# A change to a kernel

A Trainium2 kernel in raw Bass. Each change is traced through the code before it is run; then its result is given, and at the end why.

## The inputs

From the reference program:

~~~python
kernel_name = 'mk_prb_d1_jaxref_r4_a898a2'
~~~

The reference program's inputs, by name, type and shape:

~~~text
L0_attn_x: float32 [2, 1024, 1024]
L0_attn_wq: float32 [1024, 1024]
L0_attn_wk: float32 [1024, 1024]
L0_attn_wv: float32 [1024, 1024]
L0_attn_wo: float32 [1024, 1024]
L0_ffn_W_q: int32 [524288]
L0_ffn_scale: float32 [16384]
L0_ffn_zero: float32 [16384]
~~~

## The kernel

This version passes the check below. Parts that the changes do not touch are left out, as marked.

~~~python
from contextlib import ExitStack
import concourse.bass as bass
from concourse import mybir
F32 = mybir.dt.float32
F16 = mybir.dt.float16
I32 = mybir.dt.int32
ALU = mybir.AluOpType
ACT = mybir.ActivationFunctionType
AX = mybir.AxisListType
RMAX = bass.bass_isa.ReduceOp.max
P = 128
B, S, D = 2, 1024, 1024
H, HD = 32, 32
TOK = B * S
IC = D // P
TT = TOK // P
QT = S // P
PAIRS = B * H
GROUP = 64
NG = D // GROUP
VW = 2 * HD + 1
# ... lines 22 to 29 left out
BLOCKS = [(j, t) for j in KEY_ORDER for t in range(j, QT)]
SLOT = {jt: n for n, jt in enumerate(BLOCKS)}
UNIT = 4
UNITS = len(BLOCKS) // UNIT
CHUNK = 3
CHUNKS = UNITS // CHUNK
CW = CHUNK * UNIT * P
DIAGONALS = [[(0, 8, 2)], [(15, 1, 1), (16, 6, 2)], [(24, 8, 2), (29, 1, 1)]]
SEGMENTS = [(t, 0, 512, False) for t in range(4, QT)] + \
           [(t, 0, (t + 1) * P, True) for t in range(4)] + \
           [(t, 512, (t - 3) * P, True) for t in range(4, QT)]
NSEG = len(SEGMENTS)
# ... lines 42 to 50 left out
def wait(eng, sem, value):
    if isinstance(value, int) and value <= 0:
        return
    eng.wait_ge(sem, value)
def held(eng, value):
    return value if isinstance(value, int) else eng.snap(value)
def build(nc, x, wq, wk, wv, wo, w_packed, w_scale, w_zero, cos_t, sin_t, out):
# ... lines 58 to 61 left out
    o_scr = nc.dram_tensor("o_scr", (B * IC, P, 2, S), F16, kind="Internal").ap()
    x_tiles = x.rearrange("b (t p) d -> (b t) p d", p=P)
    out_tiles = out.rearrange("b (t p) d -> (b t) p d", p=P)
    with ExitStack() as whole:
        def sb(ctx, name, shape, dt):
            return ctx.enter_context(nc.sbuf_tensor(name, shape, dt))
        def sem(name):
            return whole.enter_context(nc.semaphore(name))
        banks = [whole.enter_context(nc.psum_tensor(f"bank{i}", [P, 512], F32)) for i in range(8)]
        ident = sb(whole, "ident", [P, P], F16)
# ... lines 72 to 77 left out
        ffn_scale = sb(whole, "ffn_scale", [P, 1], F32)
        xnT_h = sb(whole, "xnT_h", [P, IC, TOK], F16)
        xnT_l = sb(whole, "xnT_l", [P, IC, TOK], F16)
        def pow2_scales(dve, chain, c0, c1):
            cs = slice(c0, c1)
# ... lines 83 to 89 left out
        with step1:
# ... lines 91 to 134 left out
            with nc.Block("norm_v") as block:
                @block.sync
                def _(sp):
# ... lines 138 to 142 left out
                    wait(sp, s_wh, IC)
                    wait(sp, s_wl, IC)
# ... lines 145 to 153 left out
                def _(pool):
                    pool.memset(ident[:], 0.0).then_inc(s_id, 1)
# ... lines 156 to 158 left out
                    for k in range(2):
                        for h in range(GT):
                            pool.memset(v_st[:, k, :, (h + 1) * VW - 1:(h + 1) * VW], 1.0).then_inc(s_id, 1)
# ... lines 162 to 174 left out
                def _(act):
                    act.wait_ge(s_wup, 1)
                    for c in range(IC):
                        act.activation(wv_h[:, c, :], w_raw[:, c, :], ACT.Copy, scale=w_up[:, 2:3]).then_inc(s_wh, 1)
                    def v_high(t):
                        for n in range(2):
# ... lines 181 to 184 left out
                            act.activation(v_st[:, k, 16 * n:16 * n + 16, r * VW:r * VW + HD],
                                           banks[4 + 2 * (t % 2) + n][:].rearrange("p (h d) -> p h d", d=HD),
                                           ACT.Copy, scale=V_SCALE).then_inc(s_vh, 1)
                    for it in range(NT1):
# ... lines 189 to 191 left out
                        for r in range(GT):
# ... lines 193 to 197 left out
                            act.activation(xnT_h[:, :, t * P:(t + 1) * P],
                                           banks[0 + 2 * (t % 2)][:].bitcast(F16).rearrange("p (c s) -> p c s", s=P),
                                           ACT.Copy).then_inc(s_th, 1)
# ... lines 201 to 204 left out
                def _(dve):
                    done = [0]
                    def chain(ins):
                        done[0] += 1
                        ins.then_inc(s_chain, 1)
# ... lines 210 to 215 left out
                    def split_wv():
# ... lines 217 to 220 left out
                        for c in range(IC):
                            dve.wait_ge(s_wh, c + 1)
                            nc.vector.scalar_tensor_tensor(wv_l[:, c, :], w_raw[:, c, :], w_up[:, 2:3], wv_h[:, c, :],
                                                           ALU.mult, ALU.subtract).then_inc(s_wl, 1)
                    def v_low(t):
                        for n in range(2):
                            dve.wait_ge(s_vh, 2 * t + n + 1)
                            k, r = (t // GT) % 2, t % GT
                            nc.vector.scalar_tensor_tensor(
                                v_st[:, k, 16 * n:16 * n + 16, r * VW + HD:r * VW + 2 * HD],
                                banks[4 + 2 * (t % 2) + n][:].rearrange("p (h d) -> p h d", d=HD), V_SCALE,
                                v_st[:, k, 16 * n:16 * n + 16, r * VW:r * VW + HD],
                                ALU.mult, ALU.subtract).then_inc(s_vl, 1)
# ... lines 234 to 241 left out
                    for it in range(NT1):
                        dve.wait_ge(s_x[it % 2], 16 * (it // 2 + 1))
                        for r in range(GT):
                            for k in range(2):
                                ins = nc.vector.bn_stats(stats[:, r, k, :], xt[:, it % 2, r, 512 * k:512 * k + 512])
                        chain(ins)
                        for r in range(GT):
                            ins = nc.vector.bn_aggr(mv[:, r, :], stats[:, r, :, :].rearrange("p a b -> p (a b)"))
                        chain(ins)
# ... lines 251 to 264 left out
                        for r in range(GT):
# ... lines 266 to 270 left out
                            nc.vector.tensor_tensor(xl[:, t % 2], xt[:, it % 2, r], xh[:, t % 2],
                                                    ALU.subtract).then_inc(s_xl, 1)
                            dve.wait_ge(s_tr, 2 * t + 2)
                            nc.vector.tensor_copy(xnT_l[:, :, t * P:(t + 1) * P],
                                                  banks[1 + 2 * (t % 2)][:].bitcast(F16).rearrange("p (c s) -> p c s", s=P)
# ... lines 276 to 281 left out
                    for w in range(3):
                        ins = nc.vector.tensor_reduce(wmx[:, 13 + w:14 + w], wmx[:, 4 * w:4 * w + 4], AX.X, ALU.max)
                    ins.then_inc(s_bgm, 1)
                    dve.wait_ge(s_all4, 1)
                    for src, dst in ((13, 0), (14, 1), (15, 3)):
                        chain(nc.vector.tensor_copy(w_absmax[:, dst:dst + 1], wmx[:, src:src + 1]))
# ... lines 288 to 295 left out
                def _(pe):
                    pe.wait_ge(s_id, 2)
                    def v_product(t):
                        if t == 0:
                            pe.wait_ge(s_wh, IC)
                            pe.wait_ge(s_wl, IC)
                        pe.wait_ge(s_th, t + 1)
                        pe.wait_ge(s_tl, t + 1)
                        for n in range(2):
                            wait(pe, s_vl, 2 * (t - 2) + n + 1)
                            acc = banks[4 + 2 * (t % 2) + n]
                            cols = slice(512 * n, 512 * n + 512)
                            for c in range(IC):
                                hi, lo = xnT_h[:, c, t * P:(t + 1) * P], xnT_l[:, c, t * P:(t + 1) * P]
                                pe.matmul(acc[:], hi, wv_h[:, c, cols], start=(c == 0), stop=False)
                                pe.matmul(acc[:], hi, wv_l[:, c, cols], start=False, stop=False)
                                ins = pe.matmul(acc[:], lo, wv_h[:, c, cols], start=False, stop=(c == IC - 1))
                            ins.then_inc(s_v, 1)
                    for t in range(TT):
                        for part, ready, read, bank in ((xh, s_xh, s_th, 0), (xl, s_xl, s_tl, 1)):
                            pe.wait_ge(ready, t + 1)
                            wait(pe, read, t - 1)
                            dst = banks[bank + 2 * (t % 2)][:].bitcast(F16)
                            for c in range(IC):
                                ins = pe.transpose(dst[:, c * P:(c + 1) * P], part[:, t % 2, c * P:(c + 1) * P], ident[:])
                            ins.then_inc(s_tr, 1)
# ... lines 322 to 325 left out
        with step2:
            HG = 8
            NGRP = H // HG
            raw = sb(step2, "qk_raw", [P, 2, IC, 256], F32)
            wh = sb(step2, "qk_wh", [P, 2, IC, 2, P], F16)
            wl = sb(step2, "qk_wl", [P, 2, IC, 2, P], F16)
# ... lines 332 to 349 left out
            with nc.Block("qk") as block:
                @block.sync
                def _(sp):
# ... lines 353 to 355 left out
                    def load(g):
                        for w in range(2):
                            if not isinstance(g, int) or g > 0:
# ... lines 359 to 363 left out
                def chunk_out(eng, g, w, tc, part, ab, src):
                    scr = q_scr if w == 0 else k_scr
                    dst = scr[tc // 2, :, part, 16 * ab:16 * ab + 16, 512 * (tc % 2):512 * (tc % 2) + 512]
                    return eng.dma_start(dst[bass.ds(g * HG, HG)].rearrange("h i s -> h i s"), src)
                @block.gpsimd
                def _(pool):
                    def group(g):
                        for w in range(2):
                            for tc in range(TC):
# ... lines 373 to 376 left out
                                if m >= 2 or not isinstance(g, int):
                                    wait(pool, s_rl, 2 * (n - 1))
                                nc.gpsimd.tensor_tensor(rot[:, k, 0], prod[:, k, 0], prod[:, k, 1], ALU.subtract).then_inc(s_rot, 1)
# ... lines 380 to 384 left out
                def _(act):
                    def group(g):
                        first = isinstance(g, int)
                        for w in range(2):
                            wait(act, s_raw[w], 16 * (g + 1))
                            if not first:
                                wait(act, s_ps, (g - 1) * CH + (w + 1) * TC)
                            for ab in range(2):
                                act.activation(wh[:, w, :, ab, :], raw[:, w].rearrange("p c (m a) -> p a c m", a=2)[:, ab],
                                               ACT.Copy, scale=w_up[:, w:w + 1]).then_inc(s_qwh, 1)
                        for w in range(2):
                            for tc in range(TC):
# ... lines 397 to 399 left out
                                for ab in range(2):
                                    wait(act, s_rot, 2 * n + ab + 1)
                                    if ab == 0 and (m >= 2 or not first):
                                        wait(act, s_st[k], 64 * (g * (CH // 2) + m // 2))
                                    act.activation(rh[:, k, ab], rot[:, k, ab], ACT.Copy).then_inc(s_rh, 1)
                                wait(act, s_rl, 2 * (n + 1))
                                wait(act, s_rh, 2 * (n + 1))
                                for part, src in ((0, rh), (1, rl)):
                                    for ab in range(2):
                                        chunk_out(act, g, w, tc, part, ab, src[:, k, ab]).then_inc(s_st[k], 16)
# ... lines 410 to 415 left out
                def _(dve):
                    def group(g):
                        first = isinstance(g, int)
                        if first:
                            dve.wait_ge(s_tab, 32)
                        for w in range(2):
                            for ab in range(2):
                                wait(dve, s_qwh, 4 * g + 2 * w + ab + 1)
                                for c4 in range(2):
                                    cs = slice(4 * c4, 4 * c4 + 4)
                                    ins = nc.vector.scalar_tensor_tensor(
                                        wl[:, w, cs, ab, :], raw[:, w, cs].rearrange("p c (m a) -> p a c m", a=2)[:, ab],
                                        w_up[:, w:w + 1], wh[:, w, cs, ab, :], ALU.mult, ALU.subtract)
                            ins.then_inc(s_qwl, 1)
                        def rotate(m):
# ... lines 431 to 433 left out
                            if m >= 2 or not first:
# ... lines 435 to 437 left out
                            even, odd = banks[2 * k][:], banks[2 * k + 1][:]
# ... lines 439 to 442 left out
                        def low(m):
                            k = m % 2
                            n = g * CH + m
                            for ab in range(2):
                                wait(dve, s_rh, 2 * n + ab + 1)
                                nc.vector.tensor_tensor(rl[:, k, ab], rot[:, k, ab], rh[:, k, ab],
                                                        ALU.subtract).then_inc(s_rl, 1)
                        for m in range(CH):
                            rotate(m)
                            if m >= 1:
                                low(m - 1)
                        low(CH - 1)
# ... lines 455 to 458 left out
                def _(pe):
                    def group(g):
                        first = isinstance(g, int)
                        for w in range(2):
                            wait(pe, s_qwh, 4 * g + 2 * w + 2)
                            wait(pe, s_qwl, 2 * g + w + 1)
                            for tc in range(TC):
# ... lines 466 to 468 left out
                                if m >= 2 or not first:
                                    wait(pe, s_pr, n - 1)
                                for ab in range(2):
                                    acc = banks[2 * k + ab]
                                    for c in range(IC):
                                        hi = xnT_h[:, c, 512 * tc:512 * tc + 512]
                                        lo = xnT_l[:, c, 512 * tc:512 * tc + 512]
                                        pe.matmul(acc[:], wh[:, w, c, ab], hi, start=(c == 0), stop=False)
                                        pe.matmul(acc[:], wh[:, w, c, ab], lo, start=False, stop=False)
                                        ins = pe.matmul(acc[:], wl[:, w, c, ab], hi, start=False, stop=(c == IC - 1))
                                ins.then_inc(s_ps, 1)
# ... lines 480 to 482 left out
        step3_to_5(nc, whole, sb, sem, banks, ident, xnT_h, xnT_l, w_absmax, w_up, w_down, pow2_scales,
                   exp_scale, attn_scale, ffn_scale, q_scr, k_scr, v_scr, y_scr, o_scr, x_tiles, out_tiles,
                   wo, w_packed, w_scale, w_zero)
def step3_to_5(nc, whole, sb, sem, banks, ident, xnT_h, xnT_l, w_absmax, w_up, w_down, pow2_scales,
               exp_scale, attn_scale, ffn_scale, q_scr, k_scr, v_scr, y_scr, o_scr, x_tiles, out_tiles,
               wo, w_packed, w_scale, w_zero):
    wfT_h = sb(whole, "wfT_h", [P, IC, D], F16)
    wfT_l = sb(whole, "wfT_l", [P, IC, D], F16)
    step3 = ExitStack()
    with step3:
# ... lines 493 to 513 left out
        with nc.Block("unpack") as block:
# ... lines 515 to 527 left out
            def _(act):
                act.wait_ge(s_fu, 1)
                for t in range(OT):
                    wait(act, s_ft, 2 * (t - 1))
                    act.activation(wf_h[:, t % 2], wf[:, t], ACT.Copy, scale=w_up[:, 4:5]).then_inc(s_fh, 1)
                    act.wait_ge(s_ft, 2 * t + 1)
                    act.activation(wfT_h[:, :, t * P:(t + 1) * P],
                                   banks[2 * (t % 2)][:].bitcast(F16).rearrange("p (c s) -> p c s", s=P),
                                   ACT.Copy).then_inc(s_fth, 1)
            @block.vector
            def _(dve):
                done = [0]
                def chain(ins):
                    done[0] += 1
                    ins.then_inc(s_fc, 1)
                    dve.wait_ge(s_fc, done[0])
                dve.wait_ge(s_zs, 32)
                for t in range(OT):
# ... lines 546 to 553 left out
                    for a in range(2):
                        ins = nc.vector.tensor_tensor(pairs[:, a], nib[:, k, a].rearrange("p (g m) -> p g m", g=NG), zero,
                                                      ALU.subtract)
                    chain(ins)
# ... lines 558 to 563 left out
                nc.vector.tensor_scalar(ffn_scale[:], w_down[:, 4:5], 1.0 / XN_SCALE, None, ALU.mult).then_inc(s_fu, 1)
                for t in range(OT):
                    dve.wait_ge(s_fh, t + 1)
                    wait(dve, s_ft, 2 * (t - 1))
                    nc.vector.scalar_tensor_tensor(wf_l[:, t % 2], wf[:, t], w_up[:, 4:5], wf_h[:, t % 2],
                                                   ALU.mult, ALU.subtract).then_inc(s_fl, 1)
                    dve.wait_ge(s_ft, 2 * t + 2)
                    nc.vector.tensor_copy(wfT_l[:, :, t * P:(t + 1) * P],
                                          banks[1 + 2 * (t % 2)][:].bitcast(F16).rearrange("p (c s) -> p c s", s=P)
                                          ).then_inc(s_ftl, 1)
            @block.tensor
            def _(pe):
                for t in range(OT):
                    for part, ready, read, bank in ((wf_h, s_fh, s_fth, 0), (wf_l, s_fl, s_ftl, 1)):
                        pe.wait_ge(ready, t + 1)
                        wait(pe, read, t - 1)
                        dst = banks[bank + 2 * (t % 2)][:].bitcast(F16)
                        for c in range(IC):
                            ins = pe.transpose(dst[:, c * P:(c + 1) * P], part[:, t % 2, c * P:(c + 1) * P], ident[:])
                        ins.then_inc(s_ft, 1)
    step4 = ExitStack()
    with step4:
        KR = 3 * HD
        q_st = sb(step4, "q_st", [P, 4, S], F16)
        k_st = sb(step4, "k_st", [P, 4, S], F16)
        v_st = sb(step4, "v_in", [P, 4, 2, 4 * VW], F16)
        p32 = sb(step4, "p32", [P, UNITS * 512], F32)
        p_h = sb(step4, "p_h", [P, 2, UNITS * 512], F16)
        p_l = sb(step4, "p_l", [P, 2, UNITS * 512], F16)
        neg_id = sb(step4, "neg_id", [P, P], mybir.dt.bfloat16)
        past = sb(step4, "past", [P, 2, P], mybir.dt.bfloat16)
        mx = sb(step4, "mx", [P, NSEG], F32)
        nm = sb(step4, "nm", [P, 2, QT], F32)
        m_row = sb(step4, "m_row", [P, 2 * QT], F16)
        mT = sb(step4, "mT", [2 * QT, 2, P], F16)
        c32 = sb(step4, "c32", [P, QT, VW], F32)
        rsum = sb(step4, "rsum", [P, QT], F32)
        osum = sb(step4, "osum", [P, QT, HD], F32)
        o32 = sb(step4, "o32", [P, QT, 4, HD], F32)
        o_h = sb(step4, "o_h", [P, QT * P], F16)
        o_l = sb(step4, "o_l", [P, QT * P], F16)
# ... lines 605 to 611 stand in the diff
        s_a = sem("score_segment_ready")
        s_max = sem("segment_max_ready")
        s_mc = sem("max_small_done")
        s_mr = sem("max_columns_ready")
        s_mt = sem("max_transposed")
        s_mcp = sem("max_rows_ready")
        s_b = sem("scoresT_unit_ready")
        s_exp = sem("probs_unit_ready")
        s_hi = sem("probs_high_ready")
        s_lo = sem("probs_low_dve_ready")
        s_lop = sem("probs_low_pool_ready")
        s_pv = sem("pv_tile_ready")
        s_c = sem("pv_half_copied")
        s_nc = sem("norm_small_done")
        s_norm = sem("head_normalised")
        s_oh = sem("o_high_ready")
        s_ol = sem("o_low_ready")
        s_ot = sem("o_transposed")
        s_oth = sem("oT_high_stored")
        s_otl = sem("oT_low_stored")
        s_ow = sem("oT_written")
        s_f = sem("ffn_half_ready")
        s_fe = sem("ffn_half_added")
        s_xf = [sem(f"x_half_loaded{k}") for k in range(2)]
        s_yw = [sem(f"y_half_written{k}") for k in range(2)]
        GROUPS = PAIRS // 4
        def rounds(eng, body):
            body(0, True, False)
            with eng.Fori(1, GROUPS - 1) as i:
                body(i, False, False)
            body(GROUPS - 1, False, True)
        with nc.Block("attention") as block:
            @block.sync
            def _(sp):
                def load_pair(i, j):
                    g, k = i + j // 4, j % 4
                    n = held(sp, 4 * i + j)
                    if not (isinstance(i, int) and n < 4):
                        wait(sp, s_pv, QT * (n - 3))
                    q_all = q_scr.rearrange("b h r d s -> (b h) (r d) s")[bass.ds(n, 1)].rearrange("a r s -> (a r) s")
                    k_all = k_scr.rearrange("b h r d s -> (b h) (r d) s")[bass.ds(n, 1)].rearrange("a r s -> (a r) s")
                    sp.dma_start(q_st[0:2 * HD, k], q_all).then_inc(s_ld[k], 16)
                    sp.dma_start(q_st[2 * HD:KR, k], q_all[0:HD]).then_inc(s_ld[k], 16)
                    sp.dma_start(k_st[0:HD, k], k_all[0:HD]).then_inc(s_ld[k], 16)
                    sp.dma_start(k_st[HD:KR, k], k_all).then_inc(s_ld[k], 16)
                    v_all = v_scr.rearrange("b h t p c -> (b h) t p c")[bass.ds(n, 1)].rearrange("a t p c -> p (a t) c")
                    sp.dma_start(v_st[:, k], v_all).then_inc(s_ld[k], 16)
                def max_rows(i, j):
                    n = 4 * i + j
                    wait(sp, s_mcp, n + 1)
                    for r in range(2):
                        sp.dma_start(q_st[KR + r:KR + r + 1, j % 4, :].rearrange("a (t s) -> a t s", s=P),
                                     mT[r * QT:(r + 1) * QT, j % 2, :]).then_inc(s_mrow[j % 4], 16)
                def ffn_half(i, hf):
                    cs = slice(512 * hf, 512 * hf + 512)
                    last = i if hf == 0 else held(sp, i - 1)
                    nxt = held(sp, last + 1)
                    store = not (isinstance(last, int) and last < 0)
                    load = not (isinstance(nxt, int) and nxt >= GROUPS)
                    if store:
                        wait(sp, s_fe, 2 * last + hf + 1)
                    for what in (("load", "store") if hf == 0 else ("store", "load")):
                        if what == "store" and store:
                            sp.dma_start(y_scr[bass.ds(last, 1), :, cs].rearrange("a p c -> (a p) c"),
                                         y_st[:, cs]).then_inc(s_yw[hf], 16)
                        if what == "load" and load:
                            sp.dma_start(xf[:, cs], x_tiles[bass.ds(nxt, 1), :, cs].rearrange("a p c -> (a p) c")
                                         ).then_inc(s_xf[hf], 16)
                load_pair(0, 0)
                load_pair(0, 1)
                sp.dma_start(xf[:, 0:512], x_tiles[0, :, 0:512]).then_inc(s_xf[0], 16)
                max_rows(0, 0)
                def body(i, first, last):
                    for j in range(4):
                        if not (last and j >= 2):
                            load_pair(i, j + 2)
                        if j == 0:
# ... lines 689 to 697 stand in the diff
                    g = held(sp, g)
                    count = held(sp, g + 1)
                    wait(sp, s_oth, count)
                    wait(sp, s_otl, count)
                    sp.dma_start(o_scr[bass.ds(g, 1)].rearrange("a p r s -> (a p) r s"), oT_s[:]).then_inc(s_ow, 16)
                rounds(sp, body)
                ffn_half(GROUPS, 1)
                store_group(GROUPS - 1)
                sp.wait_ge(s_ow, 16 * GROUPS)
                for hf in range(2):
                    sp.wait_ge(s_yw[hf], 16 * GROUPS)
            @block.gpsimd
            def _(pool):
                pool.memset(neg_id[:], 0.0).then_inc(s_const, 1)
                pool.memset(past[:], MASKED).then_inc(s_const, 1)
                pool.wait_ge(s_const, 2)
                pool.affine_select(out=neg_id[:], in_=neg_id[:], compare_op=ALU.not_equal, fill=-MASKED,
                                   base=0, pattern=[[-1, P]], channel_multiplier=1).then_inc(s_const, 1)
                for side in range(2):
                    sign = 1 - 2 * side
                    pool.affine_select(out=past[:, side], in_=past[:, side], compare_op=ALU.is_gt, fill=0.0, base=0,
# ... lines 719 to 733 stand in the diff
                    n = 4 * i + j
# ... lines 735 to 764 stand in the diff
                            if u % CHUNK == 0:
# ... lines 766 to 772 stand in the diff
                            if c == 0:
# ... lines 774 to 784 stand in the diff
                            exps(u)
# ... lines 786 to 808 stand in the diff
                    wait(dve, s_max, NSEG * (n + 1))
                    nc.vector.tensor_copy(nm[:, 0, 0:4], mx[:, 4:8])
                    nc.vector.tensor_tensor(nm[:, 0, 4:8], mx[:, 0:4], mx[:, 8:12], ALU.max).then_inc(s_mc, 1)
                    wait(dve, s_mc, 3 * n + 1)
                    nc.vector.tensor_scalar(nm[:, 1], nm[:, 0], -MAX_SCALE, None, ALU.mult).then_inc(s_mc, 1)
                    wait(dve, s_mc, 3 * n + 2)
                    wait(dve, s_mt, n)
                    nc.vector.tensor_copy(m_row[:, 0:QT], nm[:, 1]).then_inc(s_mc, 1)
                    wait(dve, s_mc, 3 * n + 3)
                    nc.vector.tensor_tensor(m_row[:, QT:2 * QT], nm[:, 1], m_row[:, 0:QT], ALU.subtract).then_inc(s_mr, 1)
                def low(i, j, c):
                    n = 4 * i + j
                    cs = slice(c * CW, (c + 1) * CW - POOL_W)
                    wait(dve, s_hi, CHUNKS * n + c + 1)
                    nc.vector.tensor_tensor(p_l[:, j % 2, cs], p32[:, cs], p_h[:, j % 2, cs], ALU.subtract).then_inc(s_lo, 1)
                def normalise(i, j):
                    n = 4 * i + j
# ... lines 826 to 849 stand in the diff
                max_columns(0, 0)
# ... lines 851 to 883 stand in the diff
                def segment(i, j, s):
                    n, k = 4 * i + j, j % 4
# ... lines 886 to 903 stand in the diff
                                        q_st[0:KR + 2, k, t * P:(t + tiles) * P], start=True, stop=not diagonal)
# ... lines 905 to 941 stand in the diff
                    if j % 2 == 0:
                        wait(pe, s_fe, 2 * i + hf)
# ... lines 944 to 987 stand in the diff
        wo_h = sb(step5, "wo_h", [P, IC, D], F16)
        wo_l = sb(step5, "wo_l", [P, IC, D], F16)
        y_in = sb(step5, "y_in", [P, 2, D], F32)
        y_out = sb(step5, "y_out", [P, 2, D], F32)
        oT = (xnT_h, xnT_l)
        s_wo = [sem(f"wo_loaded{c}") for c in range(4)]
        s_oT = [sem(f"oT_loaded{c}") for c in range(4)]
        s_woh = sem("wo_high_ready")
        s_wol = sem("wo_low_ready")
        s_y = [sem(f"y_loaded{k}") for k in range(2)]
        s_op = sem("out_product_ready")
        s_add = sem("out_added")
        s_out = [sem(f"out_written{k}") for k in range(2)]
        with nc.Block("project") as block:
            @block.sync
            def _(sp):
                view = wo.rearrange("(c p) n -> p c n", p=P)
                for c in range(4):
                    sp.dma_start(wo_raw[:, 2 * c:2 * c + 2, :], view[:, 2 * c:2 * c + 2, :]).then_inc(s_wo[c], 16)
                for c in range(4):
                    for r in range(2):
                        src = o_scr[IC * (c // 2):IC * (c // 2 + 1), :, r, 512 * (c % 2):512 * (c % 2) + 512]
                        sp.dma_start(oT[r][:, :, 512 * c:512 * c + 512], src.rearrange("c p s -> p c s")).then_inc(s_oT[c], 16)
                for k in range(2):
                    sp.dma_start(y_in[:, k], y_scr[k]).then_inc(s_y[k], 16)
                def body(i, last):
                    for k in range(2):
                        t = held(sp, 2 * i + k)
                        ahead = held(sp, t + 2)
                        wait(sp, s_add, 2 * t + 2)
                        sp.dma_start(out_tiles[bass.ds(t, 1)].rearrange("a p d -> (a p) d"), y_out[:, k]).then_inc(s_out[k], 16)
                        if not last:
                            sp.dma_start(y_in[:, k], y_scr[bass.ds(ahead, 1)].rearrange("a p d -> (a p) d")).then_inc(s_y[k], 16)
# ... lines 1021 to 1026 left out
            def _(act):
                for c in range(IC):
                    act.wait_ge(s_wo[c // 2], 16)
                    act.activation(wo_h[:, c, :], wo_raw[:, c, :], ACT.Copy, scale=w_up[:, 3:4]).then_inc(s_woh, 1)
            @block.vector
            def _(dve):
                for c in range(IC):
                    dve.wait_ge(s_woh, c + 1)
                    nc.vector.scalar_tensor_tensor(wo_l[:, c, :], wo_raw[:, c, :], w_up[:, 3:4], wo_h[:, c, :],
                                                   ALU.mult, ALU.subtract).then_inc(s_wol, 1)
                def body(i, first):
                    for k in range(2):
                        t = 2 * i + k
                        for n in range(2):
                            cs = slice(512 * n, 512 * n + 512)
                            wait(dve, s_op, 2 * t + n + 1)
                            if n == 0:
                                wait(dve, s_y[k], 16 * (i + 1))
                                if not first:
                                    wait(dve, s_out[k], 16 * i)
                            nc.vector.scalar_tensor_tensor(y_out[:, k, cs], banks[2 * k + n][:], attn_scale[:],
                                                           y_in[:, k, cs], ALU.mult, ALU.add).then_inc(s_add, 1)
# ... lines 1049 to 1052 left out
            def _(pe):
                pe.wait_ge(s_woh, IC)
                pe.wait_ge(s_wol, IC)
                for c in range(4):
                    pe.wait_ge(s_oT[c], 32)
                def body(i, first):
                    for k in range(2):
                        t = 2 * i + k
                        for n in range(2):
                            if not first:
                                wait(pe, s_add, 2 * (t - 2) + n + 1)
                            acc = banks[2 * k + n]
                            cs = slice(512 * n, 512 * n + 512)
                            at = bass.ds(t * P, P)
                            for c in range(IC):
                                pe.matmul(acc[:], oT[0][:, c, at], wo_h[:, c, cs], start=(c == 0), stop=False)
                                pe.matmul(acc[:], oT[0][:, c, at], wo_l[:, c, cs], start=False, stop=False)
                                ins = pe.matmul(acc[:], oT[1][:, c, at], wo_h[:, c, cs], start=False, stop=(c == IC - 1))
                            ins.then_inc(s_op, 1)
# ... lines 1072 to 1096 left out
~~~

## The check

Each version is built for the chip and then run in the instruction-level simulator with its race detector on. The run must end, and the outputs must be finite and agree with the reference within bounds. A version can fail by a data race, a semaphore race, a deadlock, NaN or inf, wrong values, a read of memory that it has not written, or a refusal by the build. The simulator fills memory that was never written with NaN and refuses most reads of bytes that still belong to an earlier tile. The race detector takes semaphore waits and drains, with what follows from them, as order. Queue order serves between TensorE's matmuls and transposes, except in the row-tile case below; on another engine it does not order a compute instruction's write after an earlier compute instruction's read, whatever the distance. It also counts as data races, when nothing orders them, two engines on one PSUM bank and 32-partition quadrant, reads included; two matmuls from different row tiles of one tiling mode into one bank and quadrant; and two Pool instructions in which different Q7 cores both read or both write the same 16 partitions, the cores being counted from each operand's start partition. A wait on an engine's compute instruction covers its earlier compute instructions. Most reads of SBUF or PSUM bytes last written under another tensor's name are refused, padding included.

## Change 1, to the kernel above

~~~diff
--- before.py
+++ after.py
@@ -605,7 +605,10 @@
         oT_s = sb(step4, "oT_s", [P, 2, QT * P], F16)
         xf = sb(step4, "xf", [P, D], F32)
         y_st = sb(step4, "y_st", [P, D], F32)
-        POOL_W = 5 * P
+        POOL_W = 8 * P
+        a_bank = [banks[0], banks[1], banks[5]]
+        b_bank = [banks[2], banks[3], banks[7]]
+        turn_bank, ffn_bank = banks[4], banks[6]
         s_ld = [sem(f"qkv_loaded{k}") for k in range(4)]
         s_const = sem("constants_ready")
         s_mrow = [sem(f"max_rows_loaded{k}") for k in range(4)]
@@ -689,9 +692,8 @@
                             ffn_half(i, 1)
                         if j == 2:
                             ffn_half(i, 0)
-                        if j == 2:
-                            if not first:
-                                store_group(i - 1)
+                        if j == 3 and not first:
+                            store_group(i - 1)
                         if not (last and j == 3):
                             max_rows(i, j + 1)
                 def store_group(g):
@@ -719,15 +721,23 @@
                                        pattern=[[sign, P]], channel_multiplier=-sign).then_inc(s_const, 1)
                 pool.wait_ge(s_const, 5)
                 pool.memset(k_st[KR:KR + 2, :, :], 1.0 / MAX_SCALE).then_inc(s_const, 1)
+                def group_low(i):
+                    wait(pool, s_oh, i)
+                    wait(pool, s_ot, 2 * (i - 1))
+                    nc.gpsimd.tensor_tensor(o_l[:], o32[:].rearrange("p t h d -> p (t h d)"), o_h[:],
+                                            ALU.subtract).then_inc(s_ol, 1)
                 def body(i, first, last):
                     for j in range(4):
                         n = 4 * i + j
+                        if j == 1 and not first:
+                            group_low(i)
                         for c in range(CHUNKS):
                             cs = slice((c + 1) * CW - POOL_W, (c + 1) * CW)
                             wait(pool, s_hi, CHUNKS * n + c + 1)
                             nc.gpsimd.tensor_tensor(p_l[:, j % 2, cs], p32[:, cs], p_h[:, j % 2, cs],
                                                     ALU.subtract).then_inc(s_lop, 1)
                 rounds(pool, body)
+                group_low(GROUPS)
             @block.scalar
             def _(act):
                 def copy_rows(i, j):
@@ -735,30 +745,29 @@
                     wait(act, s_mt, n + 1)
                     if not (isinstance(i, int) and n < 2):
                         wait(act, s_mrow[(j - 2) % 4], 32 * (i + (j - 2) // 4 + 1))
-                    act.activation(mT[:, j % 2, :], banks[7][0:2 * QT].bitcast(F16)[:, 0:P], ACT.Copy).then_inc(s_mcp, 1)
+                    act.activation(mT[:, j % 2, :], turn_bank[0:2 * QT].bitcast(F16)[:, 0:P], ACT.Copy).then_inc(s_mcp, 1)
                 def copy_pv(i, j, half):
                     n = 4 * i + j
                     wait(act, s_pv, QT * n + 4 * (half + 1))
                     if half == 0:
                         wait(act, s_norm, n)
                     act.activation(c32[:, 4 * half:4 * half + 4, :].rearrange("p t c -> p (t c)"),
-                                   banks[4 + half][:, 0:4 * VW], ACT.Copy).then_inc(s_c, 1)
-                def group_high(i, j):
-                    g = i - 1
+                                   turn_bank[:, 0:4 * VW], ACT.Copy).then_inc(s_c, 1)
+                def group_high(i):
                     wait(act, s_norm, 4 * i)
-                    wait(act, s_ot, 2 * g)
+                    wait(act, s_ot, 2 * (i - 1))
                     act.activation(o_h[:], o32[:].rearrange("p t h d -> p (t h d)"), ACT.Copy).then_inc(s_oh, 1)
-                def group_high_out(i):
-                    g = i - 1
-                    wait(act, s_ot, 2 * g + 1)
-                    wait(act, s_ow, 16 * g)
-                    act.activation(oT_s[:, 0], banks[7][:].bitcast(F16), ACT.Copy).then_inc(s_oth, 1)
+                def group_out(i, part):
+                    wait(act, s_ot, 2 * (i - 1) + part + 1)
+                    if part == 0:
+                        wait(act, s_ow, 16 * (i - 1))
+                    act.activation(oT_s[:, part], turn_bank[:].bitcast(F16), ACT.Copy).then_inc((s_oth, s_otl)[part], 1)
                 copy_rows(0, 0)
                 def body(i, first, last):
                     for j in range(4):
                         n = 4 * i + j
                         if j == 1 and not first:
-                            group_high(i, j)
+                            group_high(i)
                         def exps(u):
                             c = u // CHUNK
                             wait(act, s_b, UNITS * n + u + 1)
@@ -766,7 +775,7 @@
                                 wait(act, s_hi, CHUNKS * (n - 1) + c + 1)
                                 wait(act, s_lo, CHUNKS * (n - 1) + c + 1)
                                 wait(act, s_lop, CHUNKS * (n - 1) + c + 1)
-                            act.activation(p32[:, 512 * u:512 * u + 512], banks[2 + (u + j) % 2][:], ACT.Exp,
+                            act.activation(p32[:, 512 * u:512 * u + 512], b_bank[u % 3][:], ACT.Exp,
                                            scale=exp_scale[:]).then_inc(s_exp, 1)
                         def high(c):
                             wait(act, s_exp, UNITS * n + CHUNK * (c + 1))
@@ -774,11 +783,12 @@
                                 wait(act, s_pv, QT * (n - 1))
                             act.activation(p_h[:, j % 2, c * CW:(c + 1) * CW], p32[:, c * CW:(c + 1) * CW],
                                            ACT.Copy).then_inc(s_hi, 1)
-                        for u in range(3):
-                            exps(u)
+                        exps(0)
+                        exps(1)
+                        if j in (2, 3) and not first:
+                            group_out(i, j - 2)
+                        exps(2)
                         high(0)
-                        if j == 1 and not first:
-                            group_high_out(i)
                         if not (first and j == 0):
                             copy_pv(i, j - 1, 0)
                         for u in range(3, 6):
@@ -786,23 +796,25 @@
                         high(1)
                         if not (first and j == 0):
                             copy_pv(i, j - 1, 1)
-                        for u in range(6, 9):
-                            exps(u)
-                        high(2)
+                        exps(6)
+                        exps(7)
                         if not (last and j == 3):
                             copy_rows(i, j + 1)
+                        exps(8)
+                        high(2)
                 rounds(act, body)
                 copy_pv(GROUPS - 1, 3, 0)
                 copy_pv(GROUPS - 1, 3, 1)
-                group_high(GROUPS, 1)
-                group_high_out(GROUPS)
+                group_high(GROUPS)
+                group_out(GROUPS, 0)
+                group_out(GROUPS, 1)
             @block.vector
             def _(dve):
                 def seg_max(i, j, s):
                     n = 4 * i + j
                     t, k0, w, diagonal = SEGMENTS[s]
                     wait(dve, s_a, NSEG * n + s + 1)
-                    src = banks[s % 2][:, 0:w]
+                    src = a_bank[s % 3][:, 0:w]
                     nc.vector.tensor_reduce(mx[:, s:s + 1], src, AX.X, ALU.max).then_inc(s_max, 1)
                 def max_columns(i, j):
                     n = 4 * i + j
@@ -826,24 +838,17 @@
                     wait(dve, s_c, 2 * n + 2)
                     nc.vector.reciprocal(rsum[:], c32[:, :, 2 * HD])
                     nc.vector.tensor_tensor(osum[:], c32[:, :, 0:HD], c32[:, :, HD:2 * HD], ALU.add).then_inc(s_nc, 1)
+                    if j == 0:
+                        wait(dve, s_ol, i)
                     wait(dve, s_nc, n + 1)
                     nc.vector.tensor_tensor(o32[:, :, j % 4, :], osum[:], rsum[:].unsqueeze(2).to_broadcast([P, QT, HD]),
                                             ALU.mult).then_inc(s_norm, 1)
-                def group_low(i):
-                    wait(dve, s_oh, i)
-                    nc.vector.tensor_tensor(o_l[:], o32[:].rearrange("p t h d -> p (t h d)"), o_h[:],
-                                            ALU.subtract).then_inc(s_ol, 1)
-                def group_low_out(i):
-                    g = i - 1
-                    wait(dve, s_ot, 2 * i)
-                    wait(dve, s_ow, 16 * g)
-                    nc.vector.tensor_copy(oT_s[:, 1], banks[7][:].bitcast(F16)).then_inc(s_otl, 1)
                 def ffn_add(i, hf):
                     cs = slice(512 * hf, 512 * hf + 512)
                     wait(dve, s_f, 2 * i + hf + 1)
                     wait(dve, s_xf[hf], 16 * (i + 1))
                     wait(dve, s_yw[hf], 16 * i)
-                    nc.vector.scalar_tensor_tensor(y_st[:, cs], banks[6][:], ffn_scale[:], xf[:, cs],
+                    nc.vector.scalar_tensor_tensor(y_st[:, cs], ffn_bank[:], ffn_scale[:], xf[:, cs],
                                                    ALU.mult, ALU.add).then_inc(s_fe, 1)
                 for s in range(NSEG):
                     seg_max(0, 0, s)
@@ -851,33 +856,25 @@
                 def body(i, first, last):
                     for j in range(4):
                         ahead = not (last and j == 3)
-                        if j == 1 and not first:
-                            group_low(i)
+                        if not (first and j == 0):
+                            low(i, j - 1, 2)
                         if j in (0, 2) and not (first and j == 0):
                             ffn_add(i - 1 if j == 0 else i, 1 if j == 0 else 0)
-                        for s in range(0, 4):
-                            if ahead:
+                        if ahead:
+                            for s in range(0, 6):
                                 seg_max(i, j + 1, s)
                         low(i, j, 0)
-                        if j == 1 and not first:
-                            group_low_out(i)
-                        for s in range(4, 8):
-                            if ahead:
+                        if ahead:
+                            for s in range(6, NSEG):
                                 seg_max(i, j + 1, s)
-                        low(i, j, 1)
-                        for s in range(8, NSEG):
-                            if ahead:
-                                seg_max(i, j + 1, s)
-                        if ahead:
                             max_columns(i, j + 1)
                         if not (first and j == 0):
                             normalise(i, j - 1)
-                        low(i, j, 2)
+                        low(i, j, 1)
                 rounds(dve, body)
+                low(GROUPS - 1, 3, 2)
                 ffn_add(GROUPS - 1, 1)
                 normalise(GROUPS - 1, 3)
-                group_low(GROUPS)
-                group_low_out(GROUPS)
             @block.tensor
             def _(pe):
                 pe.wait_ge(s_const, 6)
@@ -886,18 +883,18 @@
                     t, k0, w, diagonal = SEGMENTS[s]
                     if s == 0:
                         wait(pe, s_ld[k], 80 * (i + j // 4 + 1))
-                    wait(pe, s_max, NSEG * n + s - 1)
-                    ins = pe.matmul(banks[s % 2][:, 0:w], q_st[0:KR, k, t * P:(t + 1) * P], k_st[0:KR, k, k0:k0 + w],
+                    wait(pe, s_max, NSEG * n + s - 2)
+                    ins = pe.matmul(a_bank[s % 3][:, 0:w], q_st[0:KR, k, t * P:(t + 1) * P], k_st[0:KR, k, k0:k0 + w],
                                     start=True, stop=not diagonal)
                     if diagonal:
-                        ins = pe.matmul(banks[s % 2][:, w - P:w], neg_id[:], past[:, 0], start=False, stop=True)
+                        ins = pe.matmul(a_bank[s % 3][:, w - P:w], neg_id[:], past[:, 0], start=False, stop=True)
                     ins.then_inc(s_a, 1)
                 def unit(i, j, u):
                     n, k = 4 * i + j, j % 4
                     if u == 0:
                         wait(pe, s_mrow[k], 32 * (i + 1))
-                    wait(pe, s_exp, UNITS * n + u - 1)
-                    acc = banks[2 + (u + j) % 2]
+                    wait(pe, s_exp, UNITS * n + u - 2)
+                    acc = b_bank[u % 3]
                     for col, kt, t, tiles in unit_runs(u):
                         diagonal = t == kt
                         ins = pe.matmul(acc[:, col:col + tiles * P], k_st[0:KR + 2, k, kt * P:(kt + 1) * P],
@@ -905,37 +902,38 @@
                         if diagonal:
                             ins = pe.matmul(acc[:, col:col + P], neg_id[:], past[:, 1], start=False, stop=True)
                     ins.then_inc(s_b, 1)
-                def pv(i, j, t):
+                def pv(i, j, t, group_before=None):
                     n, k = 4 * i + j, j % 4
+                    if t in (0, 3):
+                        chunks = CHUNKS * n + (2 if t == 0 else 3)
+                        wait(pe, s_hi, chunks)
+                        wait(pe, s_lo, chunks)
+                        wait(pe, s_lop, chunks)
                     if t == 0:
-                        wait(pe, s_hi, CHUNKS * (n + 1))
-                        wait(pe, s_lo, CHUNKS * (n + 1))
-                        wait(pe, s_lop, CHUNKS * (n + 1))
-                    if t % 4 == 0:
-                        wait(pe, s_c, 2 * (n - 1) + t // 4 + 1)
-                    acc = banks[4 + t // 4][:, (t % 4) * VW:(t % 4 + 1) * VW]
+                        if group_before is None:
+                            wait(pe, s_mcp, n + 2 if not (isinstance(n, int) and n == PAIRS - 1) else PAIRS)
+                        else:
+                            wait(pe, (s_oth, s_otl)[group_before], i)
+                    if t == 4:
+                        wait(pe, s_c, 2 * n + 1)
+                    acc = turn_bank[:, (t % 4) * VW:(t % 4 + 1) * VW]
                     for kt in range(t + 1):
                         at = SLOT[(kt, t)] * P
                         v = v_st[:, k, kt // 4, (kt % 4) * VW:(kt % 4 + 1) * VW]
                         pe.matmul(acc, p_h[:, j % 2, at:at + P], v, start=(kt == 0), stop=False)
                         ins = pe.matmul(acc, p_l[:, j % 2, at:at + P], v, start=False, stop=(kt == t))
                     ins.then_inc(s_pv, 1)
-                def transpose_max(i, j, after_group):
+                def transpose_max(i, j):
                     n = 4 * i + j
                     wait(pe, s_mr, n + 1)
-                    wait(pe, s_mcp, n)
-                    if after_group:
-                        wait(pe, s_otl, i)
-                    pe.transpose(banks[7][0:2 * QT].bitcast(F16)[:, 0:P], m_row[:], ident[:]).then_inc(s_mt, 1)
-                def transpose_group(i, part):
+                    wait(pe, s_c, 2 * (n - 1))
+                    pe.transpose(turn_bank[0:2 * QT].bitcast(F16)[:, 0:P], m_row[:], ident[:]).then_inc(s_mt, 1)
+                def transpose_group(i, part, turn_sem, turn):
                     src = (o_h, o_l)[part]
                     wait(pe, (s_oh, s_ol)[part], i)
-                    if part == 0:
-                        wait(pe, s_mcp, 4 * i + 2 if not (isinstance(i, int) and i == GROUPS) else PAIRS)
-                    else:
-                        wait(pe, s_oth, i)
+                    wait(pe, turn_sem, turn)
                     for t in range(QT):
-                        ins = pe.transpose(banks[7][:].bitcast(F16)[:, t * P:(t + 1) * P], src[:, t * P:(t + 1) * P], ident[:])
+                        ins = pe.transpose(turn_bank[:].bitcast(F16)[:, t * P:(t + 1) * P], src[:, t * P:(t + 1) * P], ident[:])
                     ins.then_inc(s_ot, 1)
                 def ffn(i, j):
                     hf = j // 2
@@ -944,44 +942,43 @@
                     for c in range(4 * (j % 2), 4 * (j % 2) + 4):
                         at = bass.ds(i * P, P)
                         cs = slice(512 * hf, 512 * hf + 512)
-                        pe.matmul(banks[6][:], xnT_h[:, c, at], wfT_h[:, c, cs], start=(c == 0), stop=False)
-                        pe.matmul(banks[6][:], xnT_h[:, c, at], wfT_l[:, c, cs], start=False, stop=False)
-                        ins = pe.matmul(banks[6][:], xnT_l[:, c, at], wfT_h[:, c, cs], start=False, stop=(c == IC - 1))
+                        pe.matmul(ffn_bank[:], xnT_h[:, c, at], wfT_h[:, c, cs], start=(c == 0), stop=False)
+                        pe.matmul(ffn_bank[:], xnT_h[:, c, at], wfT_l[:, c, cs], start=False, stop=False)
+                        ins = pe.matmul(ffn_bank[:], xnT_l[:, c, at], wfT_h[:, c, cs], start=False, stop=(c == IC - 1))
                         yield
                     if j % 2 == 1:
                         ins.then_inc(s_f, 1)
                     yield
                 for s in range(NSEG):
                     segment(0, 0, s)
-                transpose_max(0, 0, False)
+                transpose_max(0, 0)
                 def body(i, first, last):
                     for j in range(4):
+                        n = 4 * i + j
                         ahead = not (last and j == 3)
                         behind = not (first and j == 0)
+                        before = j - 2 if j in (2, 3) and not first else None
                         filler = ffn(i, j)
-                        if j == 1 and not first:
-                            transpose_group(i, 0)
                         for u in range(UNITS):
                             unit(i, j, u)
-                            if ahead:
-                                segment(i, j + 1, u)
-                            if behind and u < QT:
-                                pv(i, j - 1, u)
-                            if u in (1, 3, 5, 7):
+                            if ahead and u < 6:
+                                segment(i, j + 1, 2 * u)
+                                segment(i, j + 1, 2 * u + 1)
+                            if u % 2 == 1:
                                 next(filler)
-                            if u == 4 and j == 1 and not first:
-                                transpose_group(i, 1)
-                        if ahead:
-                            for s in range(UNITS, NSEG):
-                                segment(i, j + 1, s)
+                            if behind:
+                                for t in {2: (0, 1, 2, 3), 4: (4, 5), 5: (6, 7)}.get(u, ()):
+                                    pv(i, j - 1, t, before)
+                            if u == 7 and ahead:
+                                transpose_max(i, j + 1)
                         next(filler)
-                        if ahead:
-                            transpose_max(i, j + 1, j == 1 and not first)
+                        if j in (1, 2) and not first:
+                            transpose_group(i, j - 1, s_mcp, n + 2)
                 rounds(pe, body)
                 for t in range(QT):
                     pv(GROUPS - 1, 3, t)
-                transpose_group(GROUPS, 0)
-                transpose_group(GROUPS, 1)
+                transpose_group(GROUPS, 0, s_c, 2 * PAIRS)
+                transpose_group(GROUPS, 1, s_oth, GROUPS)
     step5 = ExitStack()
     with step5:
         wo_raw = sb(step5, "wo_raw", [P, IC, D], F32)
~~~

### Trace

1. Hunks in order.
 - POOL_W becomes 1024; `a_bank` = banks 0,1,5; `b_bank` = 2,3,7; `turn_bank` = 4; `ffn_bank` = 6.
 - SP: `store_group(i - 1)` moves from j=2 to j=3.
 - Pool: gains `group_low` (o32, o_h to o_l, s_ol).
 - ACT: turn_bank copies; `group_out` for both parts (s_oth, s_otl); exps on `b_bank[u % 3]`; `copy_rows` moves before exps(8).
 - DVE: seg_max on three banks; `wait(dve, s_ol, i)` in normalise; group work removed; `low(.,2)` deferred to the next pair.
 - PE: three-bank waits, one bank for pv, max transpose and group transposes, new schedule.

2. Constants: QT=8, 36 blocks, UNITS=9, CHUNKS=3, CW=1536, NSEG=12, GROUPS=16, PAIRS=64. The bank lists {0,1,5}, {2,3,7}, {4}, {6} are disjoint. DVE handles columns 0..511 of a chunk and Pool 512..1535; `low` ends at `(c + 1) * CW - POOL_W`, so the split tiles exactly.

3. Score banks. Segment s reuses the bank of s-3; `wait(pe, s_max, NSEG * n + s - 2)` asks for the max of segment s-3. At a pair border, s=0 needs 12n-2, which is segment 9 of pair n-1, bank 0 as well since 12 divides by 3. Units: unit 0 needs s_exp 9n-2, which is exps(6) of the previous pair, bank 6%3=0. Unit 8 needs 9n+6, exps(5). Both close.

4. Does `pv` read p_h/p_l too early? At t=0 it waits two chunks, at t=3 the third. KEY_ORDER is left out, but DIAGONALS as (start, step, count) gives first slots 0,8,15,16,22,24,29,32, and run lengths 8,7,1,6,2,5,3,4, hence keys 0,1,7,2,6,3,5,4. Tiles t=0..2 use keys 0,1,2, slots at most 16, below 24. Tile 3 uses slot 24, chunk 2, and waits `CHUNKS * n + 3`. Closed. The third chunk's s_lo is now given by `low(i, j - 1, 2)`, first in the DVE body, so count 3n+3 arrives in order.

5. turn_bank, steady trip i=5. At j=1: pv(20) tiles 0..3 wait `s_mcp, n + 2` = 22, the copy of pair 21's rows, transposed in the preceding body. ACT copies half 0 at s_pv 8n+4; t=4 waits `s_c, 2 * n + 1`; half 1 is copied; `transpose_max(5,2)` waits `s_c, 2 * (n - 1)` = 42, both halves of pair 20. Then `transpose_group(5, 0, s_mcp, 23)` waits for pair 22's rows. At j=2 pv waits s_oth >= 5, at j=3 s_otl >= 5. Every PE write follows the ACT read of the previous contents.

6. First trips: transpose_max no longer waits s_mcp. For pair 1 (i=0, j=0) no pv precedes and s_c 0 is skipped. Can it overwrite bank 4 before copy_rows(0,0) reads it? PE's unit(0,0,0) waits `s_mrow[k], 32`; those DMAs were issued after SP's `wait(sp, s_mcp, n + 1)` = 1. Ordered.

7. Last trip: at i=15, j=3 there is no transpose_max. pv(15,3,0) waits s_mcp 64, already met, s_hi 191 and s_lo 191. ACT's high(1) of pair 63 precedes copy_pv(15,2,1), so s_hi does not cover that read of bank 4. Is there a race? s_lo 191 is `low(15,3,1)`, which DVE issues after `normalise(15,2)`, whose first line is `wait(dve, s_c, 2 * n + 2)` = 126, the half-1 copy of pair 62. The order therefore passes through DVE and closes it. Final group: part 0 waits s_c 128, part 1 waits s_oth 16.

8. Accumulation in bank 4: the Trainium skill states that a first matmul clears the has_written bits of its whole bank and quadrants, not the data. Tiles are finished one after another, so an earlier tile's sum is complete when the next starts. Groups in the bank never interleave, and transposes overwrite. Closed.

9. o32, o_h, o_l on Pool. All three are SBUF, legal for GpSimd. RAW: group_low waits s_oh i, itself after s_norm 4i. WAR on o_l: `s_ot, 2 * (i - 1)`. WAR on o_h: group_high waits the same s_ot, and the second transpose waited s_ol, so Pool's read is covered. WAR on o32: normalise(i,0) waits s_ol i; slots 1..3 come later, and slot 3 in normalise(i,-1) belongs to the group not yet read. All start at partition 0, so each Q7 core keeps its partitions.

10. oT_s: part 0 waits `s_ow, 16 * (i - 1)`; part 1 follows on ACT, so the wait covers it. Stores of groups 0..i-2 number i-1. SP's store at j=3 waits s_oth and s_otl = i, raised by ACT at j=2 and j=3.

11. p32 and p_h reuse. exps(6) of pair n waits s_lo 3(n-1)+3, given at the start of DVE's same body. p_h and p_l [j%2]: `if c == 0` waits s_pv 8(n-1), all pv of pair n-2, and those waited for every s_lo and s_lop at t=3. DVE's and Pool's p_l writes follow s_hi. osum/rsum: copy_pv half 0 waits s_norm n, so the next normalise is ordered after the earlier multiply.

12. Deadlock, body j. PE u=0,1 need old exps. ACT runs exps(0), exps(1), then group_out, whose transpose PE issued at the end of the preceding body. PE u=2: unit 2, segments 4,5, then pv; its s_lo third chunk is DVE's first instruction and waits on ACT's previous high(2). For j=2,3 the s_oth or s_otl wait needs group_out, which ACT reaches without exps(2). ACT exps(2), high(0), copy_pv half 0 lets PE pass t=4 at u=4. DVE's low(0) sits between maxima 5 and 6; segment 9 at u=4 needs max 6, and high(0) needs only unit 2. Clear.
 Later: max_columns needs segments through u=5; transpose_max at u=7 precedes unit 8, as copy_rows precedes exps(8). normalise needs copy_pv half 1, ahead of exps(6). group_high at j=1 needs normalise of body 0.

13. Pool at j=1 needs s_oh from ACT's start of j=1; normalise(i,0) then gets s_ol. SP at j=2 waits s_fe 2i+1 from DVE body 2, needing only PE body 1; its max_rows(i,3) is needed in body 3. SP at j=3: store_group waits ACT's group_out in body 3, and segments there use pair 4i+4, loaded at j=2. No cycle.

14. The ffn generator yields four times at u=1,3,5,7 and a fifth time after the loop, where s_f is attached; its five `next` calls match. s_fe and s_yw counts are as before. Each changed semaphore has one incrementing engine: s_ol Pool, s_otl ACT.

15. Weighing: no fault is left. The riskiest new access is pv(15,3,0) into bank 4 after the last copy of pair 62, closed by `low(i, j, 1)` standing after `normalise(i, j - 1)` and by its s_c wait. The expectation is that the version runs to the end with matching outputs; residual doubt lies in left-out lines.

Verdict before the run: it passes the check (chance of passing: 90 in 100).

### Result

The version passed the check.

## Why change 1 passed

A near version failed with a data race:

~~~text
RaceCondition: Single-core race (core 0)
WRITE(o32) without proper synchronization with prior op READ(o32) which is Pool instruction #112, but this WRITE is only synchronized with Pool instructions through #111.
Prior Instruction I-4126 :  PL TensorTensor wait:S[o_transposed]>=R[Pool_tmp_4123] out=[dt.float16@o_l_set:[[1024, 128], [1, 1024]]] in=[dt.float32@o32_set:[[1024, 128], [1, 1024]], dt.float16@o_h_set:[[1024, 128], [1, 1024]]] op=AluOpType.subtract  update:S[o_low_ready]++1
[cut]
~~~

From that version to this one:

~~~diff
--- before.py
+++ after.py
@@ -839,4 +839,6 @@
                     nc.vector.reciprocal(rsum[:], c32[:, :, 2 * HD])
                     nc.vector.tensor_tensor(osum[:], c32[:, :, 0:HD], c32[:, :, HD:2 * HD], ALU.add).then_inc(s_nc, 1)
+                    if j == 0:
+                        wait(dve, s_ol, i)
                     wait(dve, s_nc, n + 1)
                     nc.vector.tensor_tensor(o32[:, :, j % 4, :], osum[:], rsum[:].unsqueeze(2).to_broadcast([P, QT, HD]),
~~~

The change moves the o_l subtraction from DVE to Pool: Pool's `group_low` now reads all of `o32` while DVE goes on to write the next group into it. The most fragile place is `normalise(i, 0)`, the first write into the buffer that group i-1 still occupies.

In the passing kernel the subtraction was a DVE instruction issued before that `normalise`, whose wait on DVE's own `s_nc` covered the earlier read. On Pool, `s_nc` says nothing of it. The lines `if j == 0:` / `wait(dve, s_ol, i)` restore the order. Pool's `s_ol` also covers ACT's read of `o32`, since `group_low` waits `s_oh`. Slots 1 to 3 come later on the same queue, behind that wait.

The near version lacks exactly these two lines. Its message gives a `WRITE(o32)` not synchronized with a Pool `TensorTensor` that subtracts `o_h` from `o32`, writes `o_l` and raises `o_low_ready`: that is `group_low`. The writer is not named; it is likely the `normalise` multiply for j = 0. The deciding rule comes from the check's own statement and the message: a semaphore wait must order a write after another engine's earlier read.

The trace in hindsight. The forecast was right. Step 9 decided it: it names `normalise(i,0) waits s_ol i` as the guard for `o32`, which the near version's race confirms. Step 15 ranks the bank 4 reuse by `pv(15,3,0)` as riskiest; that chain recounts correctly (`s_lo` 191, `s_c` 126), and the near run broke at the `o32` guard instead. 

Step 4 rebuilt the left-out `KEY_ORDER` from `DIAGONALS`, an inference. Step 11 relies on the `exps` guard `if u % CHUNK == 0:`, which is printed. The pass settles in the simulator the doubts over bank 4, the third chunk and deadlock; a run on the chip is not run.

To carry over. When a read of a shared buffer moves from one engine to another, check that the next writer of that buffer waits on the new reader's semaphore, or on that of an engine that has waited for it, because a wait on the old engine's own semaphore no longer covers the read.
